# A change to a kernel

A Trainium2 kernel in raw Bass for eight cores. Each change is traced through the code before it is run; then its result is given, and at the end why.

## The inputs

The reference program's inputs, by name, type and shape, before any split over the cores:

~~~text
x: float32 [32, 56, 128]
ctx_768: float32 [32, 1500, 96]
g_xattn: float32 [1]
g_ffn: float32 [1]
L0_xattn_Wq: float32 [128, 128]
L0_xattn_bq: float32 [128]
L0_xattn_Wk: float32 [96, 128]
L0_xattn_bk: float32 [128]
L0_xattn_Wv: float32 [96, 128]
L0_xattn_bv: float32 [128]
L0_xattn_Wo: float32 [128, 128]
L0_xattn_bo: float32 [128]
L0_ffn_Wg: float32 [128, 8]
L0_ffn_bg: float32 [8]
L0_ffn_W1: float32 [8, 128, 512]
L0_ffn_b1: float32 [8, 512]
L0_ffn_W2: float32 [8, 512, 128]
L0_ffn_b2: float32 [8, 128]
~~~

## The kernel

This version passes the check below. Parts that the changes do not touch are left out, as marked.

~~~python
from contextlib import ExitStack
import numpy as np
import concourse.bass as bass
from concourse import mybir
F32 = mybir.dt.float32
F32R = mybir.dt.float32r
ALU = mybir.AluOpType
ACT = mybir.ActivationFunctionType
AX_X = mybir.AxisListType.X
NCORES = 8
P = 128
BATCHES, NQ, D = 32, 56, 128
NK, KD = 1500, 96
HEADS = 16
NE, HID = 8, 512
B = BATCHES // NCORES
TILES = 2
TP = B * NQ // TILES
TOK = B * NQ
HD = D // HEADS
QUADS = 4
QH = HEADS // QUADS
# ... lines 23 to 25 left out
KEY_COLS = {"wk": D, "ident": P}
QUERY_COLS = {"wq": D, "bq": 1, "head_mask": HEADS, "quad_mask": QH, "wv": D}
LATER_COLS = {"gate_in": 2, "bo": D, "wo": D, "wg": NE, "bg": NE, "b1": NU, "b2": D, "lower": NE * NE}
def columns(table):
    at, found = 0, {}
    for name, width in table.items():
# ... lines 32 to 37 left out
def gated_xattn_moe(nc, x, ctxT_in, key_in, query_in, later_in, W1, W2, out):
    CR = KD + 1
    SCALE = float(HD) ** -0.5
    LN_EPS, GATE_EPS = 1e-5, 1e-12
    EULER = float(np.e)
    KT = 12
    KP = NK // KT
    GT = 4
    NG = KT // GT
    CK = GT * KP
    HQ = HEADS * NQ
    HALF = HQ // 2
    QN = QH * NQ
    SR = 3 * QR
    KS = SR + 1
    MT = HQ // P
    MN = MT * NG
    MH = -(-HALF // P)
    PAIRS = HEADS // 2
    PQ = 2 * NQ
    VW = 32
# ... lines 59 to 81 stand in the diff
    LOGITS_STEP, GATES_STEP, BIAS_STEP = 3, 18, 20
    HIDDEN_STEPS = (7, 10, 13, 16, 21)
    CTX_STEPS = (6, 9, 12)
    GW = SL * TP
    GATE_STEPS = 16
    assert KT * KP == NK and MT * P == HQ and TILES * TP == TOK and TP == 2 * NQ
    with ExitStack() as stack:
        def sb(name, shape, dt=F32):
            return stack.enter_context(nc.sbuf_tensor(name, shape, dt))
        def psum(name, shape):
# ... lines 92 to 99 stand in the diff
        query_w = sb("query_w", [P, QUERY_W])
        later = sb("later", [P, LATER_W])
        def part_of(packed, table, name):
            return packed[:, table[name][0]:table[name][1]]
        wk_rows, ident = part_of(key_w, KEY_AT, "wk")[0:CR], part_of(key_w, KEY_AT, "ident")
        wq, bq_c, head_mask, quad_mask, wv = (part_of(query_w, QUERY_AT, n) for n in QUERY_COLS)
        wv_rows = wv[0:CR]
        gate_in, bo_b, wo, wg, bg_b, b1_cols, b2_rows, lower = (
            part_of(later, LATER_AT, n) for n in LATER_COLS)
        gate_tanh = sb("gate_tanh", [P, 2])
        bo_gated = sb("bo_gated", [TP, D])
        minus_half = sb("minus_half", [TP, TILES])
        ln_eps_c = sb("ln_eps_c", [TP, TILES])
        euler = sb("euler", [TP, NE])
        zero = sb("zero", [P, 1])
        x_nat = sb("x_nat", [TP, TILES, D])
        xn = sb("xn", [TP, TILES, D])
# ... lines 117 to 126 left out
        q_h = [sb(f"q_h{k}", [P, HEADS, NQ], F32R) for k in range(2)]
        q_quad = [sb(f"q_quad{k}", [P, QUADS, QN], F32R) for k in range(2)]
        ctx_gelu = sb("ctx_gelu", [P, NE * GW])
        ctxT = [ctx_gelu[0:CR, k * NK:(k + 1) * NK].rearrange("c (t p) -> c t p", p=KP) for k in range(2)]
        ctx_h = sb("ctx_h", [CR, 2, CK], F32R)
        ctx_l = sb("ctx_l", [CR, 2, CK], F32R)
        wk_h = sb("wk_h", [CR, D], F32R)
        wk_l = sb("wk_l", [CR, D], F32R)
        key_h = [sb(f"key_h{k}", [P, KT, KP], F32R) for k in range(2)]
        key_l = [sb(f"key_l{k}", [P, KT, KP], F32R) for k in range(2)]
        keys = sb("keys", [P, 2, QUADS, KT, KP], F32R)
        select = key_l[1][:].rearrange("p t k -> p (t k)")[:, 0:5 * QUADS * QR].rearrange(
            "p (g k r) -> p g k r", g=QUADS, k=5)
        part_max = sb("part_max", [P, MT, NG])
        key_full = sb("key_full", [P, NG, CK])
        neg_max = sb("neg_max", [P, MT, P - SR], F32R)
# ... lines 143 to 145 left out
        val = [val_all[0:KP, k] for k in range(2)]
        prob_all = sb("prob_all", [P, SLOTS, HQ])
        prob = [prob_all[0:KP, k] for k in range(SLOTS)]
# ... lines 149 to 151 left out
        heads = sb("heads", [TP, D])
        headsT = sb("headsT", [P, TP])
        x_bo = sb("x_bo", [TP, TILES, D])
        x1 = sb("x1", [TP, TILES, D])
        xn2 = sb("xn2", [TP, D])
# ... lines 157 to 162 left out
        x_out = sb("x_out", [TP, TILES, D])
# ... lines 164 to 177 left out
        ctx_part = [sem(f"ctx_part{g}") for g in range(NG)]
# ... lines 179 to 182 left out
        k_part_copied = [sem(f"k_part{g}_copied") for g in range(NG)]
# ... lines 184 to 209 left out
        q_h_ready = sem("q_h_ready")
# ... lines 211 to 216 left out
        first_h_ready = sem("first_h_ready")
        k_full_ready = sem("k_full_ready")
        k_h_ready = sem("k_h_ready")
        k_l_ready = sem("k_l_ready")
        max_scored = sem("max_scored")
        max_reduced = sem("max_reduced")
# ... lines 223 to 226 left out
        val_copied = sem("val_copied")
        scored = sem("scored")
        exp_done = sem("exp_done")
# ... lines 230 to 236 left out
        projected = sem("projected")
        x_bo_ready = sem("x_bo_ready")
        x1_ready = sem("x1_ready")
        x2_transposed = sem("x2_transposed")
        x2T_ready = sem("x2T_ready")
        logits_done = sem("logits_done")
        gate_step = sem("gate_step")
        gate_exp = sem("gate_exp")
        gates_transposed = sem("gates_transposed")
        gates_copied = sem("gates_copied")
        biases_done = sem("biases_done")
        biases_added = sem("biases_added")
        hidden_done = sem("hidden_done")
        hidden_kept = sem("hidden_kept")
# ... lines 251 to 256 stand in the diff
        steps = {}
# ... lines 258 to 274 stand in the diff
            for g, step in enumerate(VALUE_STEPS.get(b, ())):
                steps[b, step].append(("value", b + 1, g))
        for b, step, name in ((2, ACC_STEP, "acc"), (2, HEADS_STEP, "heads"), (2, PROJECT_STEP, "project"),
                              (2, TOKENS_STEP, "tokens"), (3, LOGITS_STEP, "logits"), (3, GATES_STEP, "gates"),
                              (3, BIAS_STEP, "biases")):
            steps[b, step].append((name,))
        def jobs_after(u):
            return steps[units[u][0], u % STEPS]
        order = [("key", 0, 0), ("key", 0, 1)] + FRONT
        for u in range(len(units)):
# ... lines 285 to 291 stand in the diff
        def rows_of(b):
            return 2 * (b + 1)
        def read_of(job):
            if job[0] == "key":
                return k_full_ready, NG * job[1] + job[2] + 1
            if job[0] == "value":
                return val_copied, NG * job[1] + job[2] + 1
            if job[0] == "row":
                return rows_placed, 2 * job[1] + job[2] + 1
# ... lines 301 to 306 stand in the diff
            if job[0] not in ("max", "select"):
                bank = FRONT_BANKS.get(job, "misc")
                bank_wait[job] = (q_mix_copied, 2) if job == ("key", 1, 1) else bank_read[bank]
                bank_read[bank] = read_of(job)
# ... lines 311 to 331 stand in the diff
            def load_ctx(b):
                if b >= 2:
                    sp.wait_ge(k_projected, NG * (b - 1))
                    sp.wait_ge(val_done, NG * (b - 1))
                sp.dma_start(ctxT[b % 2][0:KD], ctxT_in[b][0:KD].rearrange("c (t p) -> c t p", p=KP)
                             ).then_inc(ctx_loaded[b % 2], 16)
            def load_ctx_ones(k):
                sp.dma_start(ctxT[k][KD:CR], ctxT_in[k][KD:CR].rearrange("c (t p) -> c t p", p=KP)
                             ).then_inc(ctx_ones_loaded, 16)
            def copy_key_rows(b, g, tiles, copied):
                for n, part in enumerate((key_h[b % 2], key_l[b % 2], key_h[b % 2])):
                    sp.dma_start(keys[n * QR:(n + 1) * QR, b % 2, g, tiles].bitcast(F32),
                                 part[g * QR:(g + 1) * QR, tiles].bitcast(F32)).then_inc(copied, 16)
            def copy_keys(b):
                sp.wait_ge(k_l_ready, NG * (b + 1))
# ... lines 347 to 354 left out
            for g in range(NG):
                sp.dma_start(ctxT[0][0:KD, GT * g:GT * g + GT],
                             ctxT_in[0][0:KD, g * CK:(g + 1) * CK].rearrange("c (t p) -> c t p", p=KP)
# ... lines 358 to 364 left out
            for k, first in ((0, 2), (1, 0), (1, 2)):
                sp.dma_start(keys[SR:KS, k, first:first + 2].bitcast(F32), keys[SR:KS, 0, 0:2].bitcast(F32)
                             ).then_inc(ones_copied, 16)
            for g in range(NG):
# ... lines 369 to 383 left out
                sp.wait_ge(summed, NE * (t + 1))
                sp.dma_start(out[:, t], x_out[:, t]).then_inc(out_stored, 16)
            sp.wait_ge(out_stored, 16 * TILES)
        @block.gpsimd
        def _(pool):
            def root(n, tiles):
                pool.wait_ge(ln_var[n], tiles.stop)
                nc.gpsimd.tensor_tensor(out=var_eps[n][:, tiles], in0=mean_var[n][:, tiles, 1], in1=ln_eps_c[:, tiles],
                                        op=ALU.add).then_inc(ln_eps[n], 1)
                pool.wait_ge(ln_eps[n], tiles.stop if n else 1)
                nc.gpsimd.tensor_tensor(out=rstd[n][:, tiles], in0=var_eps[n][:, tiles], in1=minus_half[:, tiles],
                                        op=ALU.pow).then_inc(ln_rstd[n], 1)
            def spread_heads(b, n):
# ... lines 397 to 403 stand in the diff
                    in1=head_mask[:, heads8].rearrange("p (h a) -> p h a", a=1).to_broadcast([P, HEADS // 2, NQ]),
                    op=ALU.mult).then_inc(q_h_ready, 1)
            def spread_quads(b):
                tokens = slice(b * NQ, (b + 1) * NQ)
                if b >= 2:
                    pool.wait_ge(scored, units_of(b - 2))
                else:
                    pool.wait_ge(q_mix_copied, QUADS // 2)
                for g in range(QUADS):
                    last = nc.gpsimd.tensor_tensor(
                        out=q_quad[b % 2][0:3 * QR, g].rearrange("p (h q) -> p h q", q=NQ),
                        in0=q_mix[:, g:g + 1, tokens].to_broadcast([3 * QR, QH, NQ]),
                        in1=quad_mask[0:3 * QR].rearrange("p (h a) -> p h a", a=1).to_broadcast([3 * QR, QH, NQ]),
                        op=ALU.mult)
                last.then_inc(q_quad_ready, 1)
            def gate_exponentials(t):
                pool.wait_ge(gate_step, GATE_STEPS * t + 3)
                nc.gpsimd.tensor_tensor(out=lexp[:], in0=euler[:], in1=logit[:], op=ALU.pow).then_inc(gate_exp, 1)
            def value_ones(k):
                nc.gpsimd.memset(val[k][:, :, :, HD * 2:VC], 1.0).then_inc(val_ones_ready, 1)
            def split_high(b, g):
                i = NG * b + g
                pool.wait_ge(k_full_ready, i + 1)
                if b >= 2 and g == 0:
                    for n in range(b == 2, 2):
# ... lines 429 to 435 stand in the diff
            def split_low(b, g):
                i = NG * b + g
                tiles = slice(GT * g, GT * g + GT)
                if b == 0:
                    pool.wait_ge(first_h_ready, g + 1)
                    pool.wait_ge(k_full_ready, i + 1)
                else:
                    pool.wait_ge(k_h_ready, i - NG + 1)
                nc.gpsimd.tensor_tensor(out=key_l[b % 2][:, tiles].rearrange("c t p -> c (t p)"),
                                        in0=key_full[:, i % NG],
                                        in1=key_h[b % 2][:, tiles].rearrange("c t p -> c (t p)").bitcast(F32),
                                        op=ALU.subtract).then_inc(k_l_ready, 1)
            def ctx_low(b, g):
                i = NG * (b - 2) + g
                pool.wait_ge(ctx_h_ready, i + 1)
                if i >= 2:
                    pool.wait_ge(k_projected, 2 * NG + i - 1)
# ... lines 453 to 472 left out
            for g in range(1, NG):
# ... lines 474 to 476 left out
            for g in range(NG):
                split_high(1, g)
                split_low(1, g)
            nc.gpsimd.tensor_tensor(out=wk_h[:], in0=wk_rows, in1=zero[0:CR].to_broadcast([CR, D]), op=ALU.add
# ... lines 481 to 491 left out
            for g in range(1, NG):
# ... lines 493 to 502 left out
            for g in range(1, NG):
# ... lines 504 to 508 left out
            nc.gpsimd.tensor_tensor(out=x_bo[:], in0=x_nat[:],
                                    in1=bo_gated[:].rearrange("p (a d) -> p a d", a=1).to_broadcast([TP, TILES, D]),
# ... lines 511 to 516 left out
        def _(act):
            act.dma_start(key_w[:], key_in).then_inc(key_w_loaded, 16)
            act.dma_start(query_w[:], query_in).then_inc(query_w_loaded, 16)
            def key_job(b, g):
                i = NG * b + g
                bank = bank_of(("key", b, g))
                act.wait_ge(k_projected, i + 1)
                if b == 0:
                    nc.scalar.activation(key_h[0][:, GT * g:GT * g + GT],
                                         bank[:, 0:CK].rearrange("c (t p) -> c t p", p=KP),
                                         ACT.Copy).then_inc(first_h_ready, 1)
                else:
                    act.wait_ge(k_l_ready, i - NG + 1)
                nc.scalar.activation(key_full[:, i % NG], bank[:, 0:CK], ACT.Copy).then_inc(k_full_ready, 1)
            def row_job(b, n):
                first, end = ((0, MH), (MH, MT))[n]
# ... lines 533 to 535 left out
                nc.scalar.activation(q_quad[b % 2][SR:KS].rearrange("p g n -> p (g n)")[:, first * P:end * P],
                                     misc_ps[0:KS - SR, 0:(end - first) * P], ACT.Copy).then_inc(rows_placed, 1)
            def round_ctx(b, g):
                i = NG * (b - 2) + g
                act.wait_ge(ctx_loaded[b % 2], 16 * ((b + 1) // 2))
                if i >= 2:
                    act.wait_ge(k_projected, 2 * NG + i - 1)
                nc.scalar.activation(ctx_h[:, i % 2], ctxT[b % 2][:, GT * g:GT * g + GT].rearrange("c t p -> c (t p)"),
                                     ACT.Copy).then_inc(ctx_h_ready, 1)
            def value_job(b, g):
                act.wait_ge(val_done, NG * b + g + 1)
                nc.scalar.activation(val[b % 2][:, GT * g:GT * g + GT, :, 0:2 * HD],
                                     bank_of(("value", b, g))[0:KP].rearrange("k (t p d) -> k t p d", t=GT, d=2 * HD),
                                     ACT.Copy).then_inc(val_copied, 1)
# ... lines 550 to 557 left out
            def do(job):
                if job[0] == "key":
                    key_job(*job[1:])
                elif job[0] == "value":
                    value_job(*job[1:])
                elif job[0] == "row" and job[1] >= 1:
# ... lines 564 to 573 left out
            act.wait_ge(q_copied, 1)
            nc.scalar.activation(q_round[:], q_full[:], ACT.Copy).then_inc(q_rounded, 1)
            for job in FRONT:
                if job == ("select",):
                    act.wait_ge(q_selected, 1)
                    for a in range(QUADS // 2):
                        nc.scalar.activation(q_mix[:, 2 * a:2 * a + 2],
                                             scores_ps[0:SR, a, 0:2 * TOK].rearrange("p (g q) -> p g q", g=2),
                                             ACT.Copy).then_inc(q_mix_copied, 1)
                do(job)
            act.wait_ge(later_loaded, 16)
            nc.scalar.activation(gate_tanh[:], gate_in, ACT.Tanh).then_inc(tanh_ready, 1)
            for u, (b, t, n) in enumerate(units):
                step = u % STEPS
# ... lines 588 to 600 stand in the diff
                act.wait_ge(hidden_kept, 2 * n + 2)
                nc.scalar.activation(gelu[0][:, 2 * n:2 * n + 2], gelu[0][:, 2 * n:2 * n + 2], ACT.Gelu
                                     ).then_inc(gelu_done, 1)
            def gelu_second(e):
                if e % 2:
                    act.wait_ge(hidden_kept, NE + e // 2 + 1)
                    nc.scalar.activation(gelu[1][:, e], gelu[1][:, e], ACT.Gelu).then_inc(gelu_done, 1)
                else:
                    act.wait_ge(hidden_done, NE + e + 1)
                    for sl in range(SL):
                        units = slice(sl * TP, (sl + 1) * TP)
                        ins = nc.scalar.activation(gelu[1][:, e, units], hidden_bank(1, e)[:, units],
                                                   ACT.Gelu, bias=b1_cols[:, SL * e + sl:SL * e + sl + 1])
                    ins.then_inc(gelu_done, 1)
            for n in range(NE // 2):
                gelu_pair(n)
            for e in range(NE):
                gelu_second(e)
        @block.vector
        def _(dve):
            def norm_stats(n, t, src):
                nc.vector.bn_stats(stats[n][:, t], src).then_inc(ln_stats[n], 1)
                dve.wait_ge(ln_stats[n], t + 1)
                nc.vector.bn_aggr(mean_var[n][:, t], stats[n][:, t]).then_inc(ln_var[n], 1)
            def norm_apply(n, t, dst, src):
                dve.wait_ge(ln_rstd[n], t + 1 if n else 1)
# ... lines 627 to 643 stand in the diff
                    dve.wait_ge(neg_zeros_ready, 1)
                nc.vector.tensor_reduce(neg_max[:, first:end, 0], part_max[:, first:end], AX_X, ALU.max, negate=True
                                        ).then_inc(neg_max_ready, 1)
            def place_row(n):
                first, end = ((0, MH), (MH, MT))[n]
                dve.wait_ge(max_transposed, n + 1)
                nc.vector.tensor_copy(q_quad[0][SR:KS].rearrange("p g n -> p (g n)")[:, first * P:end * P],
                                      misc_ps[0:KS - SR, 0:(end - first) * P]).then_inc(rows_placed, 1)
            def do(job):
                if job[0] == "max":
                    max_job(*job[1:])
                elif job[0] == "row" and job[1] == 0:
                    place_row(job[2])
            def finish_acc():
                dve.wait_ge(pv_done, len(units))
                half = slice((B - 1) % 2 * NQ, ((B - 1) % 2 + 1) * NQ)
# ... lines 660 to 679 left out
            def residual(t):
                dve.wait_ge(projected, t + 1)
                dve.wait_ge(x_bo_ready, 1)
                nc.vector.scalar_tensor_tensor(out=x1[:, t], in0=misc_ps[0:TP, 0:D], scalar=gate_tanh[0:TP, 0:1],
# ... lines 684 to 689 left out
            def gate(t, i):
# ... lines 691 to 699 left out
                elif i == 1:
                    ins = nc.vector.reduce_max(lmax[:], logit[:], AX_X)
                elif i == 2:
                    ins = nc.vector.tensor_scalar(logit[:], logit[:], lmax[:], None, ALU.subtract)
                elif i == 3:
                    dve.wait_ge(gate_exp, t + 1)
                    ins = nc.vector.reduce_sum(lsum[:], lexp[:], AX_X)
                elif i == 4:
                    ins = nc.vector.reciprocal(lmax[:], lsum[:])
                elif i == 5:
                    ins = nc.vector.tensor_scalar(gates, lexp[:], lmax[:], None, ALU.mult)
                elif i in (6, 7):
# ... lines 712 to 715 left out
                elif i == 8:
                    ins = nc.vector.tensor_tensor(cmp_eq[:], cmp_eq[:],
                                                  lower[0:TP].rearrange("p (e f) -> p e f", f=NE), ALU.mult)
                elif i == 9:
                    ins = nc.vector.tensor_tensor(cmp_gt[:], cmp_gt[:], cmp_eq[:], ALU.add)
                elif i == 10:
                    ins = nc.vector.reduce_sum(rank[:], cmp_gt[:], AX_X)
                elif i == 11:
                    ins = nc.vector.scalar_tensor_tensor(out=gates, in0=rank[:], scalar=TOP - 0.5, in1=gates,
                                                         op0=ALU.is_lt, op1=ALU.mult)
                elif i == 12:
                    ins = nc.vector.reduce_sum(lsum[:], gates, AX_X)
                elif i == 13:
                    ins = nc.vector.tensor_scalar(lsum[:], lsum[:], GATE_EPS, None, ALU.max)
                elif i == 14:
# ... lines 731 to 737 left out
            def add_biases(t):
                dve.wait_ge(biases_done, t + 1)
                nc.vector.tensor_tensor(x_out[:, t], misc_ps[0:TP, 0:D], x1[:, t], ALU.add).then_inc(biases_added, 1)
# ... lines 741 to 750 left out
            def keep_hidden(t, e):
                dve.wait_ge(hidden_done, NE * t + e + 1)
                bank = hidden_bank(t, e)
                nc.vector.tensor_tensor(gelu[t][:, e].rearrange("p (s q) -> p s q", s=SL),
                                        bank[:, 0:GW].rearrange("p (s q) -> p s q", s=SL),
                                        b1_cols[:, SL * e:SL * e + SL].rearrange("p (s a) -> p s a", a=1)
                                        .to_broadcast([P, SL, TP]), ALU.add).then_inc(hidden_kept, 1)
            def first_key_ones(g):
                nc.vector.memset(keys[SR:KS, 0, g].bitcast(F32), 1.0).then_inc(first_ones_ready, 1)
# ... lines 760 to 765 left out
            for t in range(TILES):
                norm_apply(0, t, xn[:, t], x_nat[:, t])
            dve.wait_ge(key_w_loaded, 16)
            nc.vector.tensor_copy(ident_r[:], ident).then_inc(ident_ready, 1)
            dve.wait_ge(q_projected, 1)
            nc.vector.tensor_scalar(q_full[:], scores_ps[:, 0, 0:TOK], bq_c, None, ALU.add).then_inc(q_copied, 1)
            dve.wait_ge(q_copied, 1)
            heads8 = slice(0, HEADS // 2)
            nc.vector.tensor_tensor(
                q_h[0][:, heads8, :],
                q_full[:, 0:NQ].rearrange("p (a q) -> p a q", a=1).to_broadcast([P, HEADS // 2, NQ]),
                head_mask[:, heads8].rearrange("p (h a) -> p h a", a=1).to_broadcast([P, HEADS // 2, NQ]),
                ALU.mult).then_inc(first_heads_ready, 1)
            for job in FRONT:
# ... lines 780 to 786 stand in the diff
                for job in jobs_after(u):
                    do(job)
                if b == 2:
                    if step == ACC_STEP:
                        denominators(0)
                        normalise(0)
                    if step == HEADS_STEP:
                        copy_headsT(0)
                    if step == PROJECT_STEP:
                        residual(0)
                    if step == PROJECT_STEP + 3:
                        norm_apply(1, 0, xn2[:], x1[:, 0])
                    if step == TOKENS_STEP:
                        copy_tokens(0)
                if b == 3:
                    if step > LOGITS_STEP and step % 2 == 0:
                        i = 3 * (step - LOGITS_STEP - 1) // 2
                        for i in range(i, min(GATE_STEPS, i + 3)):
                            gate(0, i)
                    if step == GATES_STEP:
                        copy_gates(0)
                    if step == BIAS_STEP:
                        add_biases(0)
                    if step in HIDDEN_STEPS:
                        keep_hidden(0, HIDDEN_STEPS.index(step))
# ... lines 812 to 841 left out
        def _(pe):
            mm = nc.tensor.matmul
# ... lines 844 to 847 left out
            def key_job(b, g):
                bank = claim(("key", b, g))
                if b == 0:
                    pe.wait_ge(ctx_part[g], 16)
                    if g == 0:
                        pe.wait_ge(ctx_ones_loaded, 32)
                elif b == 1 and g == 0:
                    pe.wait_ge(ctx_loaded[1], 16)
                if b < 2:
                    mm(bank[:, 0:CK], wk_rows, ctxT[b % 2][:, GT * g:GT * g + GT], start=True, stop=True
                       ).then_inc(k_projected, 1)
                else:
                    i = NG * (b - 2) + g
                    pe.wait_ge(wk_l_ready, 1)
                    pe.wait_ge(ctx_h_ready, i + 1)
                    mm(bank[:, 0:CK], wk_h[:], ctx_h[:, i % 2], start=True, stop=False)
                    mm(bank[:, 0:CK], wk_l[:], ctx_h[:, i % 2], start=False, stop=False)
# ... lines 865 to 888 stand in the diff
                bank = claim(("row", b, n))
                pe.wait_ge(neg_max_ready, 2 * b + n + 1)
                if b == n == 0:
                    pe.wait_ge(ident_ready, 1)
                first, end = ((0, MH), (MH, MT))[n]
                for m in range(first, end):
                    last = mm(bank[0:P - SR, (m - first) * P:(m - first + 1) * P], neg_max[:, m], ident_r[:],
                              start=True, stop=True)
                last.then_inc(max_transposed, 1)
            def value_job(b, g):
                bank = claim(("value", b, g))
                if (b, g) == (0, 0):
                    pe.wait_ge(query_w_loaded, 16)
                if b >= 2 and g == 0:
                    pe.wait_ge(ctx_loaded[b % 2], 16 * ((b + 1) // 2))
                for t in range(GT):
                    last = mm(bank[0:KP, t * D:(t + 1) * D], ctxT[b % 2][:, GT * g + t], wv_rows,
                              start=True, stop=True)
                last.then_inc(val_done, 1)
            def select_quads():
                pe.wait_ge(select_ready, 1)
                pe.wait_ge(q_split, 1)
                pe.wait_ge(*read_of(("key", 0, 1)))
                for g in range(QUADS):
                    place = scores_ps[0:SR, g // 2, (g % 2) * TOK:(g % 2 + 1) * TOK]
                    mm(place, select[:, g, 0:3].rearrange("p k r -> p (k r)"), q_round[:],
                       start=True, stop=False)
                    last = mm(place, select[:, g, 2:5].rearrange("p k r -> p (k r)"), q_low[:],
                              start=False, stop=True)
                last.then_inc(q_selected, 1)
            def score_unit(u):
                b, t, n = units[u]
                if b == 0 and n == 0 and t % GT == 0:
                    pe.wait_ge(k_part_copied[t // GT], 16 * 3 * QUADS // 2)
                if t == 0:
                    if b or n:
                        pe.wait_ge(*keys_copied(b, n))
                    if n == 0:
                        pe.wait_ge(q_quad_ready, b + 1)
                    if u == 0:
                        pe.wait_ge(first_ones_ready, 2)
                        pe.wait_ge(*read_of(("key", 1, 1)))
# ... lines 931 to 947 stand in the diff
                for j in range(J):
                    last = mm(pv_ps[VW * j:VW * j + VC, r * PQ:(r + 1) * PQ], val[b % 2][:, t, J * r + j, :],
                              prob_of(u)[:, j * PQ:(j + 1) * PQ], start=(t == 0 and r == 0), stop=(t == KT - 1),
                              skip_group_check=True)
                last.then_inc(pv_done, 1)
            def transpose_acc(t):
                pe.wait_ge(acc_copied, 2 * t + 2)
                if t == 0:
                    claim(("acc",))
                else:
                    pe.wait_ge(biases_added, 1)
                for n in range(2 * R):
                    last = nc.tensor.transpose(misc_ps[0:TP, n * P:(n + 1) * P], acc[:, n // 2, n % 2], ident)
                last.then_inc(acc_transposed, 1)
# ... lines 962 to 966 left out
            def project(t):
# ... lines 968 to 970 left out
                mm(misc_ps[0:TP, 0:D], headsT[:], wo, start=True, stop=True).then_inc(projected, 1)
# ... lines 972 to 976 left out
            def make_logits(t):
# ... lines 978 to 980 left out
                mm(misc_ps[0:TP, 0:NE], x2T[:, t * TP:(t + 1) * TP], wg, start=True, stop=True).then_inc(logits_done, 1)
            def transpose_gates(t):
                pe.wait_ge(gate_step, GATE_STEPS * (t + 1))
                if t == 0:
                    claim(("gates",))
                nc.tensor.transpose(misc_ps[0:NE, 0:TP], gates_all[:, t], ident[0:TP, 0:TP]
                                    ).then_inc(gates_transposed, 1)
            def weigh_biases(t):
                pe.wait_ge(gates_copied, t + 1)
                if t == 0:
                    claim(("biases",))
                mm(misc_ps[0:TP, 0:D], gatesT[:, t * TP:(t + 1) * TP], b2_rows[0:NE], start=True, stop=True
                   ).then_inc(biases_done, 1)
            def hidden(t, e):
# ... lines 995 to 1004 stand in the diff
                    elif e >= 4:
                        pe.wait_ge(gelu_done, NE // 2 + e - 3)
                    elif e >= 2:
                        pe.wait_ge(summed, e + 1)
                bank = hidden_bank(t, e)
                for sl in range(SL):
                    last = mm(bank[:, sl * TP:(sl + 1) * TP], w1[:, e, sl * P:(sl + 1) * P],
                              x2T[:, t * TP:(t + 1) * TP], start=True, stop=True)
                last.then_inc(hidden_done, 1)
            def second(k):
                t, e = k // NE, k % NE
# ... lines 1016 to 1024 stand in the diff
                              w2[:, e, sl * D:(sl + 1) * D], start=(sl == 0), stop=(sl == SL - 1))
                last.then_inc(multiplied, 1)
            pe.wait_ge(warm_ready, 1)
            for i in range(3):
                mm(misc_ps[:, 0:448], warm[:, 0:P], warm[:, 0:448], start=True, stop=True)
            pe.wait_ge(key_w_loaded, 16)
            key_job(0, 0)
            pe.wait_ge(ln_done[0], 2)
            for t in range(TILES):
                last = nc.tensor.transpose(misc_ps[:, t * TP:(t + 1) * TP], xn[:, t], ident[0:TP, 0:TP])
            last.then_inc(xn_transposed, 1)
            key_job(0, 1)
            pe.wait_ge(xnT_copied, 1)
            pe.wait_ge(query_w_loaded, 16)
            mm(scores_ps[:, 0, 0:TOK], wq, xnT[:], start=True, stop=True).then_inc(q_projected, 1)
            def do(job):
                if job[0] == "key":
                    key_job(*job[1:])
                elif job[0] == "value":
                    value_job(*job[1:])
                elif job[0] == "max":
                    max_job(*job[1:])
                elif job[0] == "row":
                    row_job(*job[1:])
                elif job[0] == "select":
                    select_quads()
                elif job[0] == "acc":
                    transpose_acc(0)
                elif job[0] == "heads":
                    transpose_heads(0)
                elif job[0] == "project":
                    project(0)
                elif job[0] == "tokens":
                    transpose_tokens(0)
                elif job[0] == "logits":
                    make_logits(0)
                elif job[0] == "gates":
                    transpose_gates(0)
                elif job[0] == "biases":
                    weigh_biases(0)
            for job in FRONT:
                do(job)
            for u, (b, t, n) in enumerate(units):
                score_unit(u)
                for v in weighed_after(u):
                    value_unit(v)
                for job in jobs_after(u):
                    do(job)
# ... lines 1073 to 1079 stand in the diff
            hidden(0, NE - 1)
            transpose_heads(1)
            second(0)
            project(1)
            second(1)
            second(2)
            second(3)
            transpose_tokens(1)
            second(4)
            make_logits(1)
            for e in range(NE):
                hidden(1, e)
                if e + 5 < NE:
                    second(e + 5)
# ... lines 1094 to 1098 left out
def _packed(table, width, parts):
    a = np.zeros((P, width), np.float32)
    for name, v in parts.items():
        a[0:v.shape[0], table[name][0]:table[name][1]] = v
    return a
def kernel(x, ctx_768, g_xattn, g_ffn, L0_xattn_Wq, L0_xattn_bq, L0_xattn_Wk, L0_xattn_bk, L0_xattn_Wv, L0_xattn_bv,
# ... lines 1105 to 1110 left out
    part = np.arange(P)
# ... lines 1112 to 1114 left out
    query_in = _packed(QUERY_AT, QUERY_W, {
        "head_mask": (part[:, None] // HD == np.arange(HEADS)[None]).astype(np.float32),
        "quad_mask": (part[:, None] // HD % QH == np.arange(QH)[None]).astype(np.float32),
# ... lines 1118 to 1125 left out
    W2 = np.ascontiguousarray(np.asarray(L0_ffn_W2).reshape(NE, SL, P, D).transpose(2, 0, 1, 3).reshape(P, NE, HID))
    xs = np.asarray(x).reshape(NCORES, TILES, TP, D).transpose(0, 2, 1, 3)
    ctxs = np.asarray(ctx_768).reshape(NCORES, B, NK, KD).transpose(0, 1, 3, 2)
    ctxs = np.concatenate([ctxs, np.ones((NCORES, B, 1, NK), np.float32)], axis=2)
    in_maps = [{"x": np.ascontiguousarray(xs[c]), "ctxT": np.ascontiguousarray(ctxs[c]), "key": key_in,
                "query": query_in, "later": later, "W1": W1, "W2": W2} for c in range(NCORES)]
    nc = bacc.Bacc("TRN2", target_bir_lowering=False, num_devices=1)
    args = [nc.dram_tensor(f"{n}_dram", a.shape, F32, kind="ExternalInput").ap() for n, a in in_maps[0].items()]
    out = nc.dram_tensor("out_dram", (TP, TILES, D), F32, kind="ExternalOutput").ap()
    gated_xattn_moe(nc, *args, out)
    r = run_bass_kernel_spmd(nc, [{f"{n}_dram": a for n, a in m.items()} for m in in_maps],
                             core_ids=list(range(NCORES)))
    return np.concatenate([r.results[c]["out_dram"].transpose(1, 0, 2).reshape(B, NQ, D) for c in range(NCORES)],
                          axis=0)
~~~

## The check

Each version is built for the chip and then run in the instruction-level simulator with its race detector on. The run must end, and the outputs must be finite and agree with the reference within bounds. A version can fail by a data race, a semaphore race, a deadlock, NaN or inf, wrong values, a read of memory that it has not written, or a refusal by the build. The simulator fills memory that was never written with NaN and refuses most reads of bytes that still belong to an earlier tile.

## Change 1, to the kernel above

~~~diff
--- before.py
+++ after.py
@@ -59,23 +59,26 @@
     VC = 2 * HD + 1
     J, R = 4, 2
     TOP = 2
-    SLOTS = 5
+    SLOTS = 7
     STEPS = 2 * KT
     GROUP = 6
     LAG = 2 * SLOTS
-    PAIRS_OF_MAX = [(m, m + 2, g, g + 1) for g in range(NG) for m in range(0, MH, 2)]
-    FIRST_PAIRS = len(PAIRS_OF_MAX)
-    PAIRS_OF_MAX += [(MH, MH + 2, g, g + 1) for g in range(NG)] + [(MT - 1, MT, 0, 2), (MT - 1, MT, 2, NG)]
-    NP = len(PAIRS_OF_MAX)
+    LATE = 2
+    SB = 4
+    SECOND_MAX = [(m, m + 1, g) for g in range(NG) for m in range(MH, MT)]
+    MAX_JOBS = [[(m, m + 2, g) for g in range(NG) for m in range(0, MH, 2)] + SECOND_MAX]
+    MAX_JOBS += [[(m, m + 1, g) for g in range(NG) for m in range(MH)] + SECOND_MAX] * (B - 1)
+    FIRST_PAIRS = len(MAX_JOBS[0]) - len(SECOND_MAX)
     FRONT = [("key", 0, 2), ("max", 0, 0), ("select",), ("max", 0, 1), ("value", 0, 0), ("max", 0, 2),
              ("value", 0, 1), ("max", 0, 3), ("value", 0, 2), ("key", 1, 0), ("max", 0, 4),
              ("key", 1, 1), ("max", 0, 5), ("key", 1, 2), ("row", 0, 0)]
     FRONT_BANKS = {("key", 0, 0): "pv", ("key", 0, 1): "second", ("key", 0, 2): "pv", ("value", 0, 1): "pv",
                    ("key", 1, 0): "first", ("key", 1, 1): "second", ("key", 1, 2): "pv"}
-    OWN_STEPS = (0, 1, 3, 4, 5)
-    NEXT_STEPS = (9, 11, 13, 15, 17, 19, 21, 23)
-    LATE_STEPS = (1, 3, 5)
-    ROW_STEPS = (22, 8)
+    OWN_STEPS = {0: (0, 1, 1, 2, 3, 3, 4, 5, 5), 1: (0, 1, 2, 3, 4), 2: (0, 1, 2, 3), 3: (0, 1, 2, 3)}
+    NEXT_STEPS = {0: (8, 9, 10, 11, 12, 13, 14, 15, 16, 17, 18, 19, 20, 21, 22, 23),
+                  1: (7, 8, 9, 10, 11, 12, 13, 14, 15, 16, 17, 18, 19, 20, 21, 22, 23),
+                  2: (7, 8, 9, 10, 11, 12, 13, 14, 15, 16, 17, 18, 19, 20, 21, 22, 23)}
+    ROW_STEPS = {0: (21, 8), 1: (21, 6), 2: (21, 6), 3: (21, 6)}
     KEY_STEPS = (10, 14, 16)
     VALUE_STEPS = {0: (2, 4, 7), 1: (2, 4, 20), 2: (10, 16, 20)}
     ACC_STEP, HEADS_STEP, PROJECT_STEP, TOKENS_STEP = 3, 6, 8, 14
@@ -92,8 +95,8 @@
             return stack.enter_context(nc.psum_tensor(name, shape, F32))
         def sem(name):
             return stack.enter_context(nc.semaphore(name))
-        scores_ps = psum("scores_ps", [P, 2, 512])
-        prep_ps = psum("prep_ps", [P, 4, 512])
+        scores_ps = psum("scores_ps", [P, SB, 512])
+        max_ps = psum("max_ps", [P, 2, 512])
         pv_ps = psum("pv_ps", [P, 512])
         misc_ps = psum("misc_ps", [P, 512])
         key_w = sb("key_w", [P, KEY_W])
@@ -251,6 +254,8 @@
         gelu_done = sem("gelu_done")
         multiplied = sem("multiplied")
         summed = sem("summed")
+        def max_size(b, i):
+            return MAX_JOBS[b][i][1] - MAX_JOBS[b][i][0]
         units = [(b, t, n) for b in range(B) for n in range(2) for t in range(KT)]
         def units_of(b):
             return STEPS * (b + 1)
@@ -258,17 +263,14 @@
         for b in range(B):
             for step in range(STEPS):
                 steps[b, step] = []
-        for i, step in enumerate(OWN_STEPS):
-            steps[0, step].append(("max", 0, FIRST_PAIRS + i))
         for b in range(B):
+            for i, step in enumerate(OWN_STEPS[b]):
+                steps[b, step].append(("max", b, len(MAX_JOBS[b]) - len(OWN_STEPS[b]) + i))
+            for i, step in enumerate(NEXT_STEPS.get(b, ())):
+                steps[b, step].append(("max", b + 1, i))
+            steps[b, ROW_STEPS[b][1]].append(("row", b, 1))
             if b + 1 < B:
-                for i, step in enumerate(NEXT_STEPS):
-                    steps[b, step].append(("max", b + 1, i))
-                steps[b, ROW_STEPS[0]].append(("row", b + 1, 0))
-            if b >= 1:
-                for i, step in enumerate(LATE_STEPS):
-                    steps[b, step].append(("max", b, len(NEXT_STEPS) + i))
-            steps[b, ROW_STEPS[1]].append(("row", b, 1))
+                steps[b, ROW_STEPS[b][0]].append(("row", b + 1, 0))
             if b + 2 < B:
                 for g, step in enumerate(KEY_STEPS):
                     steps[b, step].append(("key", b + 2, g))
@@ -285,7 +287,7 @@
             order += jobs_after(u)
         max_order = [job[1:] for job in order if job[0] == "max"]
         row_order = [job[1:] for job in order if job[0] == "row"]
-        assert max_order == [(b, i) for b in range(B) for i in range(NP)]
+        assert max_order == [(b, i) for b in range(B) for i in range(len(MAX_JOBS[b]))]
         assert row_order == [(b, n) for b in range(B) for n in range(2)]
         for kind in ("key", "value"):
             assert [job[1:] for job in order if job[0] == kind] == [(b, g) for b in range(B) for g in range(NG)]
@@ -301,6 +303,21 @@
             return {"acc": (heads_ready, 1), "heads": (headsT_copied, 1), "project": (x1_ready, 1),
                     "tokens": (x2T_ready, 1), "logits": (gate_step, 1), "gates": (gates_copied, 1),
                     "biases": (biases_added, 1)}[job[0]]
+        def maxes_before(b):
+            return sum(len(jobs) for jobs in MAX_JOBS[:b])
+        max_at = {job: k for k, job in enumerate(max_order)}
+        max_slot, max_free = {}, {}
+        reader, singles = {}, 0
+        for job, k in max_at.items():
+            if max_size(*job) == 2:
+                max_slot[job] = 2 * (k % 2)
+            else:
+                max_slot[job] = singles % 2
+                singles += 1
+            used = range(max_slot[job], max_slot[job] + max_size(*job))
+            max_free[job] = max(reader.get(slot, 0) for slot in used)
+            for slot in used:
+                reader[slot] = k + 1
         bank_wait = {}
         bank_read = {"misc": (xnT_copied, 1), "pv": None, "first": (q_mix_copied, 1), "second": None}
         for job in order:
@@ -311,21 +328,21 @@
         def bank_of(job):
             return {"misc": misc_ps, "pv": pv_ps, "first": scores_ps[:, 0], "second": scores_ps[:, 1]}[FRONT_BANKS.get(job, "misc")]
         def max_banks(b, i):
-            m0, m1, g0, g1 = PAIRS_OF_MAX[i]
-            first = 2 * ((NP * b + i) % 2)
-            return prep_ps[:, first:first + (m1 - m0) * (g1 - g0)]
+            slot = max_slot[b, i]
+            if slot >= 2:
+                return scores_ps[:, slot:slot + 2, 0:CK]
+            return max_ps[:, slot:slot + max_size(b, i), 0:CK]
         def keys_copied(b, n):
             return k_copied[b % 2][n], 16 * 3 * (QUADS // 2) * (b // 2 + (n == 1 or b % 2 == 1))
         def prob_of(u):
             return prob[u // 2 % SLOTS][:, u % 2 * HALF:(u % 2 + 1) * HALF]
         def weighed_after(u):
-            return range(u - GROUP, u) if u and u % GROUP == 0 else ()
+            end = u - LATE
+            return range(end - GROUP, end) if end > 0 and end % GROUP == 0 else ()
         def second_bank(k):
-            return prep_ps[0:TP, k if k < 4 else k % 2, 0:D]
+            return scores_ps[0:TP, k, 0:D] if 2 <= k < 4 else max_ps[0:TP, k % 2, 0:D]
         def hidden_bank(t, e):
-            if t == 0 or e % 4 >= 2:
-                return prep_ps[:, e % 4]
-            return scores_ps[:, e % 4]
+            return max_ps[:, e % 2] if t == 0 else scores_ps[:, e % 4]
         block = stack.enter_context(nc.Block())
         @block.sync
         def _(sp):
@@ -397,7 +414,7 @@
                 tokens = slice(b * NQ, (b + 1) * NQ)
                 heads8 = slice(n * HEADS // 2, (n + 1) * HEADS // 2)
                 if b >= 2:
-                    pool.wait_ge(max_reduced, NP * (b - 1))
+                    pool.wait_ge(max_reduced, maxes_before(b - 1))
                 nc.gpsimd.tensor_tensor(
                     out=q_h[b % 2][:, heads8, :],
                     in0=q_full[:, tokens].rearrange("p (a q) -> p a q", a=1).to_broadcast([P, HEADS // 2, NQ]),
@@ -429,7 +446,7 @@
                         pool.wait_ge(*keys_copied(b - 2, n))
                     for part_copied in k_part_copied:
                         pool.wait_ge(part_copied, 16 * 3 * QUADS // 2)
-                    pool.wait_ge(max_reduced, NP * (b - 1))
+                    pool.wait_ge(max_reduced, maxes_before(b - 1))
                 nc.gpsimd.tensor_tensor(out=key_h[b % 2][:, GT * g:GT * g + GT].rearrange("c t p -> c (t p)"),
                                         in0=key_full[:, i % NG], in1=zero[:].to_broadcast([P, CK]), op=ALU.add
                                         ).then_inc(k_h_ready, 1)
@@ -588,13 +605,13 @@
                 act.wait_ge(scored, u + 1)
                 if u >= LAG:
                     act.wait_ge(pv_done, u - LAG + 1)
-                nc.scalar.activation(prob_of(u), scores_ps[0:KP, u % 2, 0:HALF], ACT.Exp, scale=SCALE
+                nc.scalar.activation(prob_of(u), scores_ps[0:KP, u % SB, 0:HALF], ACT.Exp, scale=SCALE
                                      ).then_inc(exp_done, 1)
                 if b + 2 < B and step in CTX_STEPS:
                     round_ctx(b + 2, CTX_STEPS.index(step))
                 for job in jobs_after(u):
                     do(job)
-                if step == 0 and b > 0:
+                if step == LATE and b > 0:
                     finish_acc(b - 1)
             nc.scalar.activation(table_warm[:], gate_tanh[:, 0:1], ACT.Gelu)
             def gelu_pair(n):
@@ -627,17 +644,17 @@
                 nc.vector.tensor_scalar(dst, src, mean_var[n][:, t, 0:1], rstd[n][:, t:t + 1],
                                         ALU.subtract, ALU.mult).then_inc(ln_done[n], 1)
             def max_job(b, i):
-                m0, m1, g0, g1 = PAIRS_OF_MAX[i]
-                if b >= 1 and i in (0, FIRST_PAIRS):
+                m0, m1, g = MAX_JOBS[b][i]
+                first = len(MAX_JOBS[b]) - len(SECOND_MAX)
+                if b >= 1 and i in (0, first):
                     dve.wait_ge(neg_max_ready, 2 * b - (i == 0))
-                dve.wait_ge(max_scored, NP * b + i + 1)
-                part = part_max[:, m0:m1, g0] if m1 - m0 == 2 else part_max[:, m0, g0:g1]
-                nc.vector.reduce_max(part, max_banks(b, i)[:, :, 0:CK], AX_X).then_inc(max_reduced, 1)
-                if i in (FIRST_PAIRS - 1, NP - 1):
-                    negate_max(b, i == NP - 1)
+                dve.wait_ge(max_scored, max_at[b, i] + 1)
+                nc.vector.reduce_max(part_max[:, m0:m1, g], max_banks(b, i), AX_X).then_inc(max_reduced, 1)
+                if i in (first - 1, len(MAX_JOBS[b]) - 1):
+                    negate_max(b, int(i >= first))
             def negate_max(b, n):
                 first, end = ((0, MH), (MH, MT))[n]
-                dve.wait_ge(max_reduced, NP * b + (FIRST_PAIRS, NP)[n])
+                dve.wait_ge(max_reduced, maxes_before(b + 1) - (1 - n) * len(SECOND_MAX))
                 if b >= 1:
                     dve.wait_ge(max_transposed, 2 * b + n - 1)
                 else:
@@ -780,7 +797,7 @@
                 do(job)
             for u, (b, t, n) in enumerate(units):
                 step = u % STEPS
-                if u == ROW_STEPS[1]:
+                if u == ROW_STEPS[0][1]:
                     dve.wait_ge(tanh_ready, 1)
                     nc.vector.tensor_scalar(bo_gated[:], bo_b[0:TP], gate_tanh[0:TP, 0:1], None, ALU.mult
                                             ).then_inc(bo_ready, 1)
@@ -865,24 +882,24 @@
                     pe.wait_ge(ctx_l_ready, i + 1)
                     mm(bank[:, 0:CK], wk_h[:], ctx_l[:, i % 2], start=False, stop=True).then_inc(k_projected, 1)
             def max_job(b, i):
-                m0, m1, g0, g1 = PAIRS_OF_MAX[i]
+                m0, m1, g = MAX_JOBS[b][i]
                 if i == 0:
                     if b == 0:
                         pe.wait_ge(first_heads_ready, 1)
                     else:
                         pe.wait_ge(q_h_ready, 2 * b)
-                if m1 == MH and g0 == 0:
+                if m1 > MH and g == 0:
                     pe.wait_ge(q_h_ready, 2 * b + 1)
-                if i < FIRST_PAIRS and m0 == 0:
+                if m0 == 0:
                     if b == 0:
-                        pe.wait_ge(first_h_ready, g0 + 1)
+                        pe.wait_ge(first_h_ready, g + 1)
                     else:
-                        pe.wait_ge(k_h_ready, NG * (b - 1) + g0 + 1)
-                if NP * b + i >= 2:
-                    pe.wait_ge(max_reduced, NP * b + i - 1)
+                        pe.wait_ge(k_h_ready, NG * (b - 1) + g + 1)
+                if max_free[b, i]:
+                    pe.wait_ge(max_reduced, max_free[b, i])
                 banks = max_banks(b, i)
-                for k, (m, g) in enumerate((m, g) for m in range(m0, m1) for g in range(g0, g1)):
-                    last = mm(banks[:, k, 0:CK], q_h[b % 2][:].rearrange("p h q -> p (h q)")[:, m * P:(m + 1) * P],
+                for m in range(m0, m1):
+                    last = mm(banks[:, m - m0], q_h[b % 2][:].rearrange("p h q -> p (h q)")[:, m * P:(m + 1) * P],
                               key_h[b % 2][:, GT * g:GT * g + GT], start=True, stop=True)
                 last.then_inc(max_scored, 1)
             def row_job(b, n):
@@ -931,17 +948,19 @@
                     else:
                         pe.wait_ge(ones_copied, 16 * 3)
                     pe.wait_ge(rows_placed, 2 * b + n + 1)
-                if u >= 2:
-                    pe.wait_ge(exp_done, u - 1)
+                if u >= SB:
+                    pe.wait_ge(exp_done, u - SB + 1)
                 for g in (2 * n, 2 * n + 1):
-                    last = mm(scores_ps[0:KP, u % 2, (g % 2) * QN:(g % 2 + 1) * QN], keys[0:KS, b % 2, g, t],
+                    last = mm(scores_ps[0:KP, u % SB, (g % 2) * QN:(g % 2 + 1) * QN], keys[0:KS, b % 2, g, t],
                               q_quad[b % 2][0:KS, g], start=True, stop=True)
                 last.then_inc(scored, 1)
             def value_unit(u):
                 b, t, r = units[u]
                 pe.wait_ge(exp_done, u + 1)
                 if t == 0 and r == 0:
-                    pe.wait_ge(val_copied, NG * (b + 1) + 2 * (b == 0))
+                    pe.wait_ge(val_copied, NG * (b + 1))
+                    if b == 0:
+                        pe.wait_ge(*read_of(("key", 1, 2)))
                     pe.wait_ge(val_ones_ready, min(b + 1, 2))
                     if b >= 1:
                         pe.wait_ge(acc_copied, b)
@@ -995,10 +1014,10 @@
                 if t == 0:
                     if e == 0:
                         pe.wait_ge(w1_loaded, 16 * 4)
-                    if e < 4:
-                        pe.wait_ge(max_reduced, NP * B)
+                    if e < 2:
+                        pe.wait_ge(max_reduced, maxes_before(B))
                     else:
-                        pe.wait_ge(hidden_kept, e - 3)
+                        pe.wait_ge(hidden_kept, e - 1)
                 else:
                     if e >= 4 and e % 2:
                         pe.wait_ge(hidden_kept, NE + (e - 4) // 2 + 1)
@@ -1016,9 +1035,9 @@
                 pe.wait_ge(gelu_done, e // 2 + 1 if t == 0 else NE // 2 + e + 1)
                 if k == 0:
                     pe.wait_ge(w2_loaded, 16 * 4)
-                if k < 4:
-                    pe.wait_ge(hidden_kept, NE - 3 + k)
-                else:
+                if k < 2:
+                    pe.wait_ge(hidden_kept, NE - 1 + k)
+                elif k >= 4:
                     pe.wait_ge(summed, k - 3 if k < 6 else k - 1)
                 for sl in range(SL):
                     last = mm(second_bank(k), gelu[t][:, e, sl * TP:(sl + 1) * TP],
@@ -1073,7 +1092,7 @@
                 if b == 3 and u % STEPS in HIDDEN_STEPS:
                     hidden(0, HIDDEN_STEPS.index(u % STEPS))
             hidden(0, NE - 3)
-            for v in range(len(units) - GROUP, len(units)):
+            for v in range((len(units) - 1 - LATE) // GROUP * GROUP, len(units)):
                 value_unit(v)
             hidden(0, NE - 2)
             transpose_acc(1)
~~~

### Trace

1. The hunks, in order.
   - Constants: `SLOTS` goes from 5 to 7 (`prob_all`) and `LAG` from 10 to 14. `LATE`, `SB`, `MAX_JOBS` and the step tables are new.
   - PSUM: `scores_ps` gets 4 banks and `max_ps` 2; `prep_ps` goes.
   - Job tables and asserts follow the new lists.
   - `maxes_before`, `max_at`, `max_slot`, `max_free` are new.
   - `max_banks`, `weighed_after`, `second_bank`, `hidden_bank` change.
   - Pool: two `max_reduced` thresholds.
   - ACT: `u % SB` bank, `finish_acc` at step 2.
   - DVE: `max_job`, `negate_max` and the `bo_gated` step.
   - PE: `max_job` waits, the `score_unit` exp wait, the `value_unit` first wait, the `hidden` and `second` waits, the final value range.

2. Sizes. HQ = 896, HALF = 448, MT = 7, MH = -(-448//128) = 4, NG = 3, CK = 500. PSUM banks: 4 + 2 + 1 + 1 = 8, exactly the 8 banks the Trainium skill's PSUM page gives. `prob_all` grows by 2*896*4 = 7168 bytes per partition. The other buffers are partly unseen, so no total can be formed.

3. Job lists. Batch 0 has 6 pairs + 9 = 15; the others have 12 + 9 = 21. FRONT takes 0..5 and `OWN_STEPS[0]` 6..14. `NEXT_STEPS[0]` takes 0..15 of batch 1 and `OWN_STEPS[1]` 16..20. Later batches are 17 + 4. The asserted order holds. Row (b+1,0) sits at step 21, and job 11 at step 19 or 18. Row (b,1) at 8 or 6 follows the last own job at step 5, 4 or 3.

4. Max slots. Pairs k = 0..5 use slots 0,2,0,2,0,2, so k = 1, 3, 5 write `scores_ps` banks 2 and 3. `max_free` gives 0,0,1,2,3,4. The first single, k = 6, takes slot 0, last read by k = 4, and waits 5. k = 7 waits 5 and k = 8 waits 7. Does score unit 2 overwrite bank 2 before DVE has reduced k = 5? Unit 0 waits `rows_placed` 1, which needs `negate_max(0, 0)`, which waits `max_reduced` 15 - 9 = 6. That closes it.

5. DVE maxima. Batch 1: job 0 waits `neg_max_ready` 1, job 12 waits 2. `negate_max(1, 0)` waits 36 - 9 = 27 = 15 + 12, and n = 1 waits 36. These match the jobs. Shapes are [P,1,500] into [P,1], or [P,2,500] into [P,2].

6. Score and probability rings. Unit u waits `exp_done` u-3, the exp of u-4, which read the same bank. Exp u waits `pv_done` u-13, the reader of the same half slot seven pairs ago. Could that cycle? Before score u, PE has issued values to at least u-9; exp u-4 needs `pv_done` u-17. No cycle.

7. Late values. After u = 8, units 0..5 are weighed; after u = 50, units 42..47; after u = 92, units 84..89. The final range starts at 93//6*6 = 90. `finish_acc(b-1)` at step 2 waits for values PE issues right after score 24b+2. At u = 26 PE issues values 18..23 before `("value", 2, 0)`. The TensorE page says matmuls complete in program order, so `val_done` covers the reads of `val[0]`. The first `pv_ps` write now waits `k_full_ready` 6, ACT's read of `("key", 1, 2)`, the last FRONT user of that bank.

8. The PE `max_job` waits for queries. Before: `if m1 == MH and g0 == 0: pe.wait_ge(q_h_ready, 2 * b + 1)`. After: `if m1 > MH and g == 0:`. Which columns does a job with m1 == MH read? Block m = 3 is `[:, 384:512]`. Heads 0..7 end at 8*56 = 448, so columns 448..511 belong to heads 8 and 9, the second half. For batch 0 DVE writes only `heads8 = slice(0, HEADS // 2)` with `first_heads_ready`; Pool's `spread_heads(0, 1)` writes the rest with `q_h_ready`.

9. Does another wait cover it? Job (0,1) is (2,4,0). It skips the `i == 0` wait, skips the `m0 == 0` wait, and has `max_free` 0, so it carries no wait of its own. Job (0,0) earlier waited `first_heads_ready` 1 and `first_h_ready` 1, neither of which speaks for Pool's heads. Between them `select_quads` waits `select_ready`, `q_split` and `k_full_ready`. Where Pool places `spread_heads(0, 1)` against the producers of the first two is in left-out lines. The printed lines show no edge from that write to this read. `q_h_ready` 1 is first asked for at job 6, in score step 0.

10. The same test in later batches. For b = 1, job 0 waits `q_h_ready` 2: batch 0's one increment and the first half of batch 1. Job 3 is (3,4,0) at step 11, and reads columns 448..511 of `q_h[1]`, whose increment is the third. The first wait on `q_h_ready` for that is at job 12. `k_h_ready` 1 at job 0 covers it only if Pool spreads before `split_high(1, 0)`, in unseen lines. Batches 2 and 3 have the same gap at job 3, with 4 and 6 waited where 5 and 7 are needed.

11. Write-after-read side. `spread_heads(2, n)` waits `max_reduced` 15 and `spread_heads(3, n)` 36. Both are whole batches, so the overwrite is guarded; only the fresh read is not.

12. Misc bank. Row (2,1) and heads share step 6 of batch 2, row first, and claims follow `order`. Row (3,1) waits `gate_step` 1, which DVE gives at step 4. No cycle.

13. Tail. `hidden(0, e)` uses `max_ps[e % 2]` and waits `hidden_kept` e-1, the keep of e-2. `second(0)` waits 7 and `second(1)` waits 8. `second(2)` and `second(3)` use `scores_ps` 2 and 3, free once value unit 95 waited `exp_done` 96. `hidden(1, 2)` waits `summed` 3 and `hidden(1, 3)` waits 4. `second(4)` waits `summed` 1 and `second(6)` waits 5. Banks match. `hidden(0, 7)` now needs keep 5 and `second(0)` keep 6. The DVE tail order is left out, so a cycle there can be neither shown nor excluded.

14. Weighing. The banks, rings and counts rebuilt by the change close. The fault met first is step 8: PE reads the columns of heads 8 and 9 in `q_h[0]` in job (2,4,0), while the wait for Pool's write has moved to the blocks beyond MH. Unseen Pool order behind `q_split`, `select_ready` or `k_h_ready` could hide it, in all batches at once. Otherwise the race detector should report an unordered write and read of `q_h`. The unseen DVE tail is a lesser risk.

Verdict before the run: it fails with a data race (chance of passing: 24 in 100).

### Result

The version failed with a data race.

~~~text
RaceCondition: Single-core race (core 0)
READ(q_h0) without proper synchronization with prior op WRITE(q_h0) which is Pool instruction #18, but this READ is only synchronized with Pool instructions through #17.
Prior Instruction I-175 :  PL TensorTensor out=[dt.float32r@q_h0_set+448:[[896, 128], [1, 448]]] in=[dt.float32@q_full_set:[[224, 128], [0, 8], [1, 56]], dt.float32@query_w_set+137:[[277, 128], [1, 8], [0, 56]]] op=AluOpType.mult  update:S[q_h_ready]++1
Current Instruction I-1155 :  PE Matmult out=[dt.float32@scores_ps_set+1536:[[2048, 128], [1, 500]]] in=[dt.float32r@key_h0_set:[[1500, 128], [1, 500]], dt.float32r@q_h0_set+384:[[896, 128], [1, 128]]] start_tensor_calc=True stop_tensor_calc=True tile_size=(128, 128) tile_position=(0, 0)  update:S[max_scored]++1
~~~

## Trying a fix

Steps 8 and 9 found this. Pool instruction #18, I-175, writes q_h0 from column 448 and increments q_h_ready; I-1155 reads columns 384 to 511, knowing Pool only through #17. Its output at +1536 is bank 3, the m = 3 half of job (2, 4, 0). The guard must be m1 == MH, covering step 10's jobs too.

~~~diff
--- before.py
+++ after.py
@@ -889,5 +889,5 @@
                     else:
                         pe.wait_ge(q_h_ready, 2 * b)
-                if m1 > MH and g == 0:
+                if m1 == MH and g == 0:
                     pe.wait_ge(q_h_ready, 2 * b + 1)
                 if m0 == 0:
~~~

Each batch has exactly one g = 0 job with m1 == MH: (2, 4, 0) or (3, 4, 0). It now waits for q_h_ready 2 * b + 1, and PE's later blocks follow that wait. Pool's writes depend only on whole earlier batches of maxima, so no new cycle shows. The remaining risk is the left-out DVE tail against the tighter hidden_kept waits; the printed banks and counts agree, so passing is likely. Chance of passing: 83 in 100.

The patched version passed the check.

The patched version passed the check, though not on a chip. The patch cures the fault by putting the wait back on the block that it guarded before the change; PE's work queued behind that block waits with it. Asking for `q_h_ready` 2 * b + 1 already at `i == 0` would also cure it, with more order. The forecast's "depend only on whole earlier batches of maxima" guesses at left-out lines. I-175 also reads `q_full`, and Pool's in-order queue holds other waits, such as that on `k_full_ready`.

## Why change 1 failed

The rule is that a wait belongs before the first block that reads any column of the second half, and 448 is not a multiple of 128, so that block is the last one below MH. Before the change, `m1 == MH and g0 == 0` put the wait on the pair holding it.

A chip would be exposed too: the Trainium skill's architecture overview says engines synchronise only through semaphores, so PE could read columns not yet written. Not run on a chip.

The trace in hindsight. The forecast before the first run was right. Steps 8 and 9 decided it, by asking which columns the block with m1 == MH reads and by finding no wait on that job.

Step 9 left open whether `q_split`, `select_ready` or the unseen Pool order covered the write. The result settles that they do not. Step 10's gap in batches 2 and 3 was never run to a report of its own; the patched version lacks it, since the same test catches (3, 4, 0). Step 13 rested on the left-out DVE tail; the patched version ends without deadlock in the simulator.

To carry over. When a change regroups the blocks of a loop whose input is written in two halves, compute the first block that reads anything of the second half, which may straddle the boundary, and check that the wait for the second half, or another wait that implies it, comes before that block. A wait before the first block wholly beyond the boundary is too late when an earlier block straddles it.
